# A change to a kernel

A Trainium2 kernel in Tile for eight cores. Each change is traced through the code before it is run; then its result is given, and at the end why.

## The inputs

From the reference program:

~~~python
kernel_name = 'mk_adj_preln_d1_adj_128_a03a24'
_drawn_inputs = setup_float32
def setup_float32(seed: int = 0):
    np.random.seed(seed)
    _w = jnp.asarray
    def _rec_inputs():
        import jax
        import jax.numpy as jnp
        _gk = jax.random.key(0)
        x = -0.000929 + 1 * jax.random.normal(jax.random.fold_in(_gk, 1), (8192, 128), jnp.float32)
        _a = jax.random.bernoulli(jax.random.fold_in(_gk, 2), 0.000976562, (8192, 8192))
        _a = jnp.logical_or(_a, jnp.eye(8192, dtype=bool))
        _af = _a.astype(jnp.float32)
        _af = _af * jax.random.uniform(jax.random.fold_in(_gk, 3), (8192, 8192), jnp.float32, 0.05, 1e+09)
        adj = _af
        return x, adj
    x, adj = _rec_inputs()
    def _L0_gnn_setup():
        import jax, jax.numpy as jnp
        import numpy as np
        N, F_IN, F_OUT, H = (8192, 128, 128, 4)
        NEG = -1000000000.0
        key = jax.random.key(0)
        k1, k2, k3, k4, k5 = jax.random.split(key, 5)
        x = jax.random.normal(k1, (N, F_IN), dtype=jnp.float32)
        edge = jax.random.uniform(k2, (N, N)) < 0.05
        mask = jnp.where(edge, 0.0, NEG).astype(jnp.float32)
        def xavier(k, shape, fan_in, fan_out):
            lim = float(np.sqrt(6.0 / (fan_in + fan_out)))
            return jax.random.uniform(k, shape, minval=-lim, maxval=lim, dtype=jnp.float32)
        W = xavier(k3, (H, F_IN, F_OUT), F_IN, F_OUT)
        a_src = xavier(k4, (H, F_OUT), F_OUT, 1)
        a_tgt = xavier(k5, (H, F_OUT), F_OUT, 1)
        return {'x': x, 'mask': mask, 'W': W, 'a_src': a_src, 'a_tgt': a_tgt}
    _L0_gnn_all = _L0_gnn_setup()
    _L0_gnn_in = {k: v for k, v in _L0_gnn_all.items() if k in ('W', 'a_src', 'a_tgt', )}
    del _L0_gnn_all
    return {
        "x": x,
        "adj": adj,
        "L0_gnn_W": _L0_gnn_in["W"],
        "L0_gnn_a_src": _L0_gnn_in["a_src"],
        "L0_gnn_a_tgt": _L0_gnn_in["a_tgt"],
    }
def setup_float32(seed=0):
    import zlib
    import numpy as np
    out = dict(_drawn_inputs(seed))
    spreads = {}
    factors = {}
    for name, (base, spread) in spreads.items():
        noise = np.random.default_rng([zlib.crc32(name.encode()), seed]).standard_normal(out[name].shape)
        drawn = base * np.exp(spread * noise) if base else spread * noise
        out[name] = jnp.asarray(drawn.astype(out[name].dtype))
    for name, factor in factors.items():
        out[name] = (out[name] * factor).astype(out[name].dtype)
    return out
def setup_inputs():
    return {k: jnp.asarray(v).astype(jnp.bfloat16) for k, v in setup_float32(0).items()}
~~~

## The kernel

This version passes the check below.

~~~python
from contextlib import ExitStack
from concourse import mybir, masks
import concourse.bass as bass
from concourse.kernels.custom_comms.mesh import tile_mesh_allgather_device
dt = mybir.dt
AF = mybir.ActivationFunctionType
ALU = mybir.AluOpType
AX = mybir.AxisListType
GROUPS = [list(range(8))]
NC = 8
RT = 8
H = 4
BW = 112
SW = 64
def input_shard_spec():
    rows = ("core_a", "core_b", "hbm")
    return {"x": (rows, None), "adj": (rows, None)}
def is_v(ps, c, jt, hh):
    return False
def kernel(tc, ins, outs):
    nc = tc.nc
    f32, bf, f16 = dt.float32, dt.bfloat16, dt.float16
    x, adj = ins["x"], ins["adj"]
    Wd, asd, atd = ins["L0_gnn_W"], ins["L0_gnn_a_src"], ins["L0_gnn_a_tgt"]
    out = outs[0]
    with (
        tc.sbuf_pool(name="const", bufs=1) as cp,
        tc.sbuf_pool(name="work", bufs=2) as wp,
        tc.psum_pool(name="xps", bufs=2) as xp,
        tc.psum_pool(name="accps", bufs=1) as accp,
        ExitStack() as stack,
    ):
        prostack = ExitStack()
        pr = prostack.enter_context(tc.sbuf_pool(name="pro", bufs=1))
        xj = pr.tile([128, RT, 128], bf, name="xj")
        xo = cp.tile([128, RT, 128], bf, name="xo")
        wsb = cp.tile([128, H, 128], bf, name="wsb")
        abc = pr.tile([128, 2 * H, 128], bf, name="abc")
        nc.sync.dma_start(out=xj[:], in_=x[:, :].rearrange("(b p) f -> p b f", p=128))
        nc.scalar.dma_start(out=wsb[:], in_=Wd[:, :, :].rearrange("h f o -> f h o"))
        nc.scalar.dma_start(out=abc[:, 0:H, :], in_=asd[:, :].unsqueeze(0).to_broadcast([128, H, 128]))
        nc.scalar.dma_start(out=abc[:, H:2 * H, :], in_=atd[:, :].unsqueeze(0).to_broadcast([128, H, 128]))
        nc.sync.dma_start(out=xo[:], in_=x[:, :].rearrange("(p b) f -> p b f", p=128))
        adjt = [cp.tile([128, 10, 1024], bf, name=f"adj{k}") for k in range(2)]
        def load_adj(g):
            t = adjt[g % 2]
            c = g % NC
            cols = slice(c * 1024, c * 1024 + 1024)
            for hf in range(2):
                r0 = hf * 512
                nc.sync.dma_start(
                    out=t[0:BW, hf * 5:hf * 5 + 4, :],
                    in_=adj[r0:r0 + 448, cols].rearrange("(b p) j -> p b j", p=BW),
                )
                nc.sync.dma_start(out=t[0:SW, hf * 5 + 4, :], in_=adj[r0 + 448:r0 + 512, cols])
            return t
        idf = pr.tile([128, 128], f32, name="idf")
        idb = cp.tile([128, 128], bf, name="idb")
        idh = cp.tile([128, 128], f16, name="idh")
        ones = pr.tile([128, 128], f32, name="ones")
        masks.make_identity(nc, idf[:])
        nc.vector.tensor_copy(out=idb[:], in_=idf[:])
        nc.vector.tensor_copy(out=idh[:], in_=idf[:])
        nc.vector.memset(ones[:], 1.0)
        for k in range(2):
            eng = nc.vector if k == 0 else nc.gpsimd
            eng.memset(adjt[k][SW:128, :, :], 1.0)
        aug = cp.tile([128, H, 2, 512], bf, name="aug")
        nc.gpsimd.memset(aug[:], 0.0)
        nc.gpsimd.tensor_copy(
            out=aug[0:BW, :, :, 0:448].rearrange("p h s (b k) -> p (h s) b k", b=4),
            in_=idb[0:BW, 0:BW].unsqueeze(1).unsqueeze(1).to_broadcast([BW, 2 * H, 4, BW]),
        )
        nc.gpsimd.tensor_copy(
            out=aug[0:SW, :, :, 448:512].rearrange("p h s k -> p (h s) k"),
            in_=idb[0:SW, 0:SW].unsqueeze(1).to_broadcast([SW, 2 * H, SW]),
        )
        payt = cp.tile([128, 576], f32, name="payt")
        pay0 = payt[:, 0:512].bitcast(bf)
        xs = pr.tile([128, RT], f32, name="xs")
        xc = pr.tile([128, RT, 128], f32, name="xc")
        sq = pr.tile([128, RT, 128], f32, name="sq")
        vs = pr.tile([128, RT], f32, name="vs")
        nc.vector.tensor_reduce(out=xs[:], in_=xj[:], op=ALU.add, axis=AX.X)
        nc.vector.tensor_scalar(out=xs[:], in0=xs[:], scalar1=1.0 / 128, scalar2=None, op0=ALU.mult)
        nc.vector.tensor_tensor(out=xc[:], in0=xj[:], in1=xs[:].unsqueeze(2).to_broadcast([128, RT, 128]), op=ALU.subtract)
        nc.vector.tensor_tensor(out=sq[:], in0=xc[:], in1=xc[:], op=ALU.mult)
        nc.vector.tensor_reduce(out=vs[:], in_=sq[:], op=ALU.add, axis=AX.X)
        nc.vector.tensor_scalar(out=vs[:], in0=vs[:], scalar1=1.0 / 128, scalar2=1e-5, op0=ALU.mult, op1=ALU.add)
        nc.scalar.activation(vs[:], vs[:], AF.Sqrt)
        nc.vector.reciprocal(out=vs[:], in_=vs[:])
        for b in range(RT):
            nc.vector.tensor_scalar(out=pay0[:, b * 128:b * 128 + 128], in0=xc[:, b, :], scalar1=vs[:, b:b + 1], scalar2=0.0, op0=ALU.mult, op1=ALU.max)
        prod = pr.tile([128, H, 128], f32, name="prod")
        wst = pr.tile([128, 2 * H], f32, name="wst")
        wstb = pr.tile([128, 2 * H], bf, name="wstb")
        for k in range(2):
            nc.vector.tensor_tensor(out=prod[:], in0=wsb[:], in1=abc[:, k * H:(k + 1) * H, :], op=ALU.mult)
            nc.vector.tensor_reduce(out=wst[:, k * H:(k + 1) * H], in_=prod[:], op=ALU.add, axis=AX.X)
        nc.vector.tensor_copy(out=wstb[:], in_=wst[:])
        wrep = pr.tile([128, H, 128], bf, name="wrep")
        nc.vector.tensor_copy(out=wrep[:], in_=wst[:, 0:H].unsqueeze(2).to_broadcast([128, H, 128]))
        hT = cp.tile([128, 1024], bf, name="hT")
        hTp = xp.tile([128, 1024], bf, name="X")
        for b in range(RT):
            nc.tensor.transpose(hTp[:, b * 128:b * 128 + 128], pay0[:, b * 128:b * 128 + 128], idb[:])
        nc.vector.tensor_copy(out=hT[:], in_=hTp[:])
        stp = xp.tile([128, RT, 2 * H], f32, name="X")
        for b in range(RT):
            nc.tensor.matmul(stp[:, b, :], hT[:, b * 128:b * 128 + 128], wstb[:], start=(b == 0), stop=True, skip_group_check=True)
        nc.vector.tensor_copy(out=payt[:, 512:576], in_=stp[:].rearrange("p b k -> p (b k)"))
        allt = cp.tile([128, NC, 576], f32, name="allt")
        all0 = allt[:, :, 0:512].bitcast(bf)
        tile_mesh_allgather_device(tc, allt[:], payt[:], "R p f -> S p R f", replica_groups=GROUPS)
        s08 = cp.tile([128, H, 1024], f16, name="s08")
        srow = pr.tile([1, H, 2, 512], bf, name="srow")
        for h in range(H):
            sp = xp.tile([128, 1024], f32, name="X")
            for hf in range(2):
                nc.tensor.matmul(sp[:, hf * 512:hf * 512 + 512], wrep[:, h, :], hT[:, hf * 512:hf * 512 + 512])
            nc.scalar.activation(s08[:, h, :], sp[:], AF.Copy, scale=0.8)
            nc.scalar.activation(srow[0:1, h, :, :].rearrange("p s k -> p (s k)"), sp[0:1, :], AF.Copy, scale=0.2)
        nc.scalar.dma_start(out=aug[BW:BW + 1, :, :, 0:448], in_=srow[:, :, :, 0:448])
        nc.scalar.dma_start(out=aug[SW:SW + 1, :, :, 448:512], in_=srow[:, :, :, 448:512])
        NJ = NC * RT
        stall = pr.tile([128, NJ, 2 * H], f32, name="stall")
        nc.vector.tensor_copy(
            out=stall[:].rearrange("p (r b) k -> p r (b k)", r=NC),
            in_=allt[:, :, 512:576],
        )
        smx = pr.tile([128, H], f32, name="smx")
        nc.vector.tensor_reduce(out=smx[:], in_=stall[:, :, 0:H].rearrange("p j k -> p k j"), op=ALU.max, axis=AX.X)
        smp = xp.tile([H, 128], f32, name="X")
        nc.tensor.transpose(smp[:], smx[:], idf[:])
        sm1 = pr.tile([H, 1], f32, name="sm1")
        nc.vector.tensor_reduce(out=sm1[:], in_=smp[:], op=ALU.max, axis=AX.X)
        sm2 = pr.tile([H, 128], f32, name="sm2")
        nc.vector.tensor_scalar(out=sm2[:], in0=ones[0:H, :], scalar1=sm1[:, 0:1], scalar2=None, op0=ALU.mult)
        smb = xp.tile([128, H], f32, name="X")
        nc.tensor.matmul(smb[:], sm2[:], idf[0:H, 0:H])
        smaxb = pr.tile([128, H], f32, name="smaxb")
        nc.vector.tensor_copy(out=smaxb[:], in_=smb[:])
        tcol = stall[:, :, H:2 * H]
        nthr = cp.tile([128, NJ, H], f32, name="nthr")
        nc.vector.tensor_scalar(out=nthr[:], in0=tcol, scalar1=-0.8, scalar2=None, op0=ALU.mult)
        zt = pr.tile([128, NJ, H], f32, name="zt")
        base = cp.tile([128, NJ, H], f32, name="base")
        nc.vector.tensor_tensor(out=zt[:], in0=tcol, in1=smaxb[:].unsqueeze(1).to_broadcast([128, NJ, H]), op=ALU.add)
        nc.vector.scalar_tensor_tensor(out=zt[:], in0=zt[:], scalar=0.2, in1=zt[:], op0=ALU.mult, op1=ALU.max)
        nc.vector.tensor_tensor(out=base[:], in0=tcol, in1=zt[:], op=ALU.subtract)
        prostack.close()
        wtp = stack.enter_context(tc.sbuf_pool(name="wts", bufs=17, reuse_waits="tile"))
        amax = cp.tile([128, NJ], f32, name="amax")
        bias = cp.tile([128, NJ, H], f32, name="bias")
        lsum = cp.tile([128, 2, NJ, 2], f32, name="lsum")
        racc = cp.tile([128, 1024], f32, name="racc")
        def col_max(g, t):
            c = g % NC
            t1 = wp.tile([128, 4, 1024], bf, name="t1", bufs=1)
            nc.vector.tensor_tensor(out=t1[0:BW], in0=t[0:BW, 0:4, :], in1=t[0:BW, 5:9, :], op=ALU.max)
            nc.vector.tensor_tensor(out=t1[0:BW, 0:2, :], in0=t1[0:BW, 0:2, :], in1=t1[0:BW, 2:4, :], op=ALU.max)
            nc.vector.tensor_tensor(out=t1[0:BW, 0, :], in0=t1[0:BW, 0, :], in1=t1[0:BW, 1, :], op=ALU.max)
            for k in (4, 9):
                nc.vector.tensor_tensor(out=t1[0:SW, 0, :], in0=t1[0:SW, 0, :], in1=t[0:SW, k, :], op=ALU.max)
            tp = xp.tile([128, RT, BW], bf, name="X")
            for b in range(RT):
                nc.tensor.transpose(tp[:, b, :], t1[0:BW, 0, b * 128:b * 128 + 128], idb[0:BW, 0:BW])
            js = slice(c * RT, c * RT + RT)
            nc.vector.tensor_reduce(out=amax[:, js], in_=tp[:], op=ALU.max, axis=AX.X)
            nc.vector.tensor_tensor(out=bias[:, js, :], in0=base[:, js, :], in1=amax[:, js].unsqueeze(2).to_broadcast([128, RT, H]), op=ALU.subtract)
        def tiles(ps, c, jt, t):
            j = c * RT + jt
            w = wtp.tile([128, 2, 1024], bf, name="w")
            for hh in range(2):
                h = 2 * ps + hh
                X = xp.tile([128, 1024], f32, name="X")
                v = is_v(ps, c, jt, hh)
                if not v:
                    y = wp.tile([128, 1024], f16, name="y", bufs=3)
                    nc.vector.tensor_scalar(out=y[:], in0=s08[:, h, :], scalar1=nthr[:, j, h:h + 1], scalar2=None, op0=ALU.max)
                    for hf in range(2):
                        nc.tensor.matmul(X[:, hf * 512:hf * 512 + 512], idh[:], y[:, hf * 512:hf * 512 + 512], start=True, stop=True, skip_group_check=True)
                for hf in range(2):
                    for b in range(5):
                        k, n = (BW + 1, BW) if b < 4 else (SW + 1, SW)
                        o = hf * 512 + b * BW
                        nc.tensor.matmul(
                            X[:, o:o + n], t[0:k, hf * 5 + b, jt * 128:jt * 128 + 128], aug[0:k, h, hf, b * BW:b * BW + n],
                            start=(v and b == 0), stop=True, skip_group_check=True,
                        )
                src = X
                if v:
                    src = wp.tile([128, 1024], f32, name="xv", bufs=2)
                    nc.vector.scalar_tensor_tensor(out=src[:], in0=s08[:, h, :], scalar=nthr[:, j, h:h + 1], in1=X[:], op0=ALU.max, op1=ALU.add)
                nc.scalar.activation(w[:, hh, :], src[:], AF.Exp, bias=bias[:, j, h:h + 1], accum_out=lsum[:, ps, j, hh:hh + 1])
            return w
        def exchange(ps, c):
            js = slice(c * RT, c * RT + RT)
            pay = wp.tile([128, RT, 2, 2], f32, name="pay")
            nc.vector.tensor_copy(out=pay[:, :, :, 0], in_=amax[:, js].unsqueeze(2).to_broadcast([128, RT, 2]))
            nc.vector.tensor_copy(out=pay[:, :, :, 1], in_=lsum[:, ps, js, :])
            ev = wp.tile([128, NC, RT * 4], f32, name="ev")
            tile_mesh_allgather_device(tc, ev[:], pay[:].rearrange("p a b k -> p (a b k)"), "R p f -> S p R f", replica_groups=GROUPS)
            e4 = ev[:].rearrange("p r (q k) -> p r q k", k=2)
            Q = 2 * RT
            mx = wp.tile([128, Q], f32, name="mx")
            nc.vector.tensor_reduce(out=mx[:], in_=e4[:, :, :, 0].rearrange("p r q -> p q r"), op=ALU.max, axis=AX.X)
            d = wp.tile([128, NC + 1, Q], f32, name="d")
            nc.vector.tensor_tensor(out=d[:, 0:NC, :], in0=e4[:, :, :, 0], in1=mx[:].unsqueeze(1).to_broadcast([128, NC, Q]), op=ALU.subtract)
            nc.vector.tensor_tensor(out=d[:, NC, :], in0=pay[:].rearrange("p a b k -> p (a b) k")[:, :, 0], in1=mx[:], op=ALU.subtract)
            nc.scalar.activation(d[:], d[:], AF.Exp)
            el = wp.tile([128, NC, Q], f32, name="el")
            nc.vector.tensor_tensor(out=el[:], in0=d[:, 0:NC, :], in1=e4[:, :, :, 1], op=ALU.mult)
            lg = wp.tile([128, Q], f32, name="lg")
            nc.vector.tensor_reduce(out=lg[:], in_=el[:].rearrange("p r q -> p q r"), op=ALU.add, axis=AX.X)
            nc.vector.reciprocal(out=lg[:], in_=lg[:])
            cc = wp.tile([128, RT, 2], f32, name="cc")
            nc.vector.tensor_tensor(out=cc[:].rearrange("p a b -> p (a b)"), in0=lg[:], in1=d[:, NC, :], op=ALU.mult)
            hc = wp.tile([128, RT, 2, 128], bf, name="hc")
            for jt in range(RT):
                for hh in range(2):
                    nc.vector.tensor_scalar(out=hc[:, jt, hh, :], in0=all0[:, c, jt * 128:jt * 128 + 128], scalar1=cc[:, jt, hh:hh + 1], scalar2=None, op0=ALU.mult)
            return hc
        acc = {}
        def main(g, jt, hc, w):
            ps, c = divmod(g, NC)
            if ps not in acc:
                acc[ps] = accp.tile([128, 2, 1024], f32, name="acc")
            for hh in range(2):
                for hf in range(2):
                    nc.tensor.matmul(
                        acc[ps][:, hh, hf * 512:hf * 512 + 512], hc[:, jt, hh, :], w[:, hh, hf * 512:hf * 512 + 512],
                        start=(c == 0 and jt == 0), stop=(c == NC - 1 and jt == RT - 1),
                    )
        def finish(ps):
            for hh in range(2):
                h = 2 * ps + hh
                z = wp.tile([128, 1024], bf, name="z")
                nc.vector.tensor_copy(out=z[:], in_=acc[ps][:, hh, :])
                v = xp.tile([128, RT, 128], f32, name="X")
                for b in range(RT):
                    zb = z[:].rearrange("f (p b) -> f b p", b=RT)
                    hb = hT[:].rearrange("f (p b) -> f b p", b=RT)
                    nc.tensor.matmul(v[:, b, :], zb[:, b, :], wsb[:, h, :], start=(b % 4 == 0), stop=False, skip_group_check=True)
                    nc.tensor.matmul(v[:, b, :], hb[:, b, :], idb[:], start=False, stop=True, skip_group_check=True)
                vf = v[:].rearrange("p b o -> p (b o)")
                mn = wp.tile([128, 1024], f32, name="mn", bufs=1)
                nc.vector.tensor_scalar(out=mn[:], in0=vf, scalar1=0.0, scalar2=None, op0=ALU.min)
                nc.scalar.activation(mn[:], mn[:], AF.Exp)
                if h == 0:
                    nc.vector.scalar_tensor_tensor(out=racc[:], in0=vf, scalar=0.0, in1=mn[:], op0=ALU.max, op1=ALU.add)
                else:
                    nc.vector.scalar_tensor_tensor(out=mn[:], in0=vf, scalar=0.0, in1=mn[:], op0=ALU.max, op1=ALU.add)
                    nc.vector.tensor_tensor(out=racc[:], in0=racc[:], in1=mn[:], op=ALU.add)
        G = 2 * NC
        prev = None
        for g in range(G):
            ps, c = divmod(g, NC)
            t = load_adj(g)
            if ps == 0:
                col_max(g, t)
            ws = []
            for jt in range(RT):
                if prev is not None:
                    main(g - 1, jt, prev[0], prev[1][jt])
                ws.append(tiles(ps, c, jt, t))
            hc = exchange(ps, c)
            if g == NC:
                finish(0)
            prev = (hc, ws)
        for jt in range(RT):
            main(G - 1, jt, prev[0], prev[1][jt])
        finish(1)
        stack.close()
        fp = stack.enter_context(tc.sbuf_pool(name="finp", bufs=1, reuse_waits="tile"))
        res = cp.tile([128, 1024], bf, name="res")
        nc.vector.tensor_scalar(out=racc[:], in0=racc[:], scalar1=0.25, scalar2=-1.0, op0=ALU.mult, op1=ALU.add)
        nc.vector.tensor_tensor(out=res[:], in0=racc[:], in1=xo[:].rearrange("p b f -> p (b f)"), op=ALU.add)
        fin = fp.tile([128, NC, 1024], bf, name="fin")
        tile_mesh_allgather_device(tc, fin[:], res[:], "R p f -> S p R f", replica_groups=GROUPS)
        nc.sync.dma_start(out=out[:, :].rearrange("(r p b) f -> p r (b f)", r=NC, p=128), in_=fin[:])
~~~

## The check

Each version is built for the chip and then run in the instruction-level simulator with its race detector on. The run must end, and the outputs must be finite and agree with the reference within bounds. A version can fail by a data race, a semaphore race, a deadlock, NaN or inf, wrong values, a read of memory that it has not written, or a refusal by the build. The simulator fills memory that was never written with NaN and refuses most reads of bytes that still belong to an earlier tile. Tile gives a tile its slot at its first write; tiles of one tag take their slots in the order in which the code first writes them, while other ready work may be reordered; a deadlock over slots is found when the kernel is built.

## Change 1, to the kernel above

~~~diff
--- before.py
+++ after.py
@@ -15,8 +15,11 @@
 def input_shard_spec():
     rows = ("core_a", "core_b", "hbm")
     return {"x": (rows, None), "adj": (rows, None)}
-def is_v(ps, c, jt, hh):
-    return False
+SIZES0 = (8,) * 8
+SIZES1 = (8,) * 7 + (4, 2, 2)
+LAG = 2
+def is_v(ps, j, hh):
+    return ((2 * j + hh) * 3) % 10 >= 3
 def kernel(tc, ins, outs):
     nc = tc.nc
     f32, bf, f16 = dt.float32, dt.bfloat16, dt.float16
@@ -62,9 +65,12 @@
         nc.vector.tensor_copy(out=idb[:], in_=idf[:])
         nc.vector.tensor_copy(out=idh[:], in_=idf[:])
         nc.vector.memset(ones[:], 1.0)
+        onesb = pr.tile([1, 1024], bf, name="onesb")
+        nc.vector.memset(onesb[:], 1.0)
         for k in range(2):
-            eng = nc.vector if k == 0 else nc.gpsimd
-            eng.memset(adjt[k][SW:128, :, :], 1.0)
+            nc.scalar.dma_start(out=adjt[k][BW:BW + 1, :, :], in_=onesb[:].unsqueeze(1).to_broadcast([1, 10, 1024]))
+            for q in (4, 9):
+                nc.scalar.dma_start(out=adjt[k][SW:SW + 1, q, :], in_=onesb[:])
         aug = cp.tile([128, H, 2, 512], bf, name="aug")
         nc.gpsimd.memset(aug[:], 0.0)
         nc.gpsimd.tensor_copy(
@@ -75,22 +81,25 @@
             out=aug[0:SW, :, :, 448:512].rearrange("p h s k -> p (h s) k"),
             in_=idb[0:SW, 0:SW].unsqueeze(1).to_broadcast([SW, 2 * H, SW]),
         )
-        payt = cp.tile([128, 576], f32, name="payt")
-        pay0 = payt[:, 0:512].bitcast(bf)
-        xs = pr.tile([128, RT], f32, name="xs")
-        xc = pr.tile([128, RT, 128], f32, name="xc")
-        sq = pr.tile([128, RT, 128], f32, name="sq")
-        vs = pr.tile([128, RT], f32, name="vs")
-        nc.vector.tensor_reduce(out=xs[:], in_=xj[:], op=ALU.add, axis=AX.X)
-        nc.vector.tensor_scalar(out=xs[:], in0=xs[:], scalar1=1.0 / 128, scalar2=None, op0=ALU.mult)
-        nc.vector.tensor_tensor(out=xc[:], in0=xj[:], in1=xs[:].unsqueeze(2).to_broadcast([128, RT, 128]), op=ALU.subtract)
-        nc.vector.tensor_tensor(out=sq[:], in0=xc[:], in1=xc[:], op=ALU.mult)
-        nc.vector.tensor_reduce(out=vs[:], in_=sq[:], op=ALU.add, axis=AX.X)
-        nc.vector.tensor_scalar(out=vs[:], in0=vs[:], scalar1=1.0 / 128, scalar2=1e-5, op0=ALU.mult, op1=ALU.add)
-        nc.scalar.activation(vs[:], vs[:], AF.Sqrt)
-        nc.vector.reciprocal(out=vs[:], in_=vs[:])
-        for b in range(RT):
-            nc.vector.tensor_scalar(out=pay0[:, b * 128:b * 128 + 128], in0=xc[:, b, :], scalar1=vs[:, b:b + 1], scalar2=0.0, op0=ALU.mult, op1=ALU.max)
+        hpay = cp.tile([128, 1024], bf, name="hpay")
+        stpay = cp.tile([128, 64], f32, name="stpay")
+        pay0 = hpay[:]
+        bst = pr.tile([128, RT, 6], f32, name="bst")
+        mv = pr.tile([128, RT, 2], f32, name="mv")
+        rstd = pr.tile([128, RT], f32, name="rstd")
+        hn = pr.tile([128, RT, 128], bf, name="hn")
+        for b in range(RT):
+            nc.vector.bn_stats(out=bst[:, b, :], in_=xj[:, b, :])
+        for b in range(RT):
+            nc.vector.bn_aggr(out=mv[:, b, :], in_=bst[:, b, :])
+        nc.vector.tensor_scalar(out=rstd[:], in0=mv[:, :, 1], scalar1=1e-5, scalar2=None, op0=ALU.add)
+        nc.scalar.activation(rstd[:], rstd[:], AF.Sqrt)
+        nc.vector.reciprocal(out=rstd[:], in_=rstd[:])
+        warm = pr.tile([128, 1], f32, name="warm")
+        nc.scalar.activation(warm[:], rstd[:, 0:1], AF.Exp, scale=0.0)
+        for b in range(RT):
+            nc.vector.tensor_scalar(out=hn[:, b, :], in0=xj[:, b, :], scalar1=mv[:, b, 0:1], scalar2=rstd[:, b:b + 1], op0=ALU.subtract, op1=ALU.mult)
+        nc.vector.tensor_scalar(out=pay0, in0=hn[:].rearrange("p b f -> p (b f)"), scalar1=0.0, scalar2=None, op0=ALU.max)
         prod = pr.tile([128, H, 128], f32, name="prod")
         wst = pr.tile([128, 2 * H], f32, name="wst")
         wstb = pr.tile([128, 2 * H], bf, name="wstb")
@@ -98,7 +107,7 @@
             nc.vector.tensor_tensor(out=prod[:], in0=wsb[:], in1=abc[:, k * H:(k + 1) * H, :], op=ALU.mult)
             nc.vector.tensor_reduce(out=wst[:, k * H:(k + 1) * H], in_=prod[:], op=ALU.add, axis=AX.X)
         nc.vector.tensor_copy(out=wstb[:], in_=wst[:])
-        wrep = pr.tile([128, H, 128], bf, name="wrep")
+        wrep = cp.tile([128, H, 128], bf, name="wrep")
         nc.vector.tensor_copy(out=wrep[:], in_=wst[:, 0:H].unsqueeze(2).to_broadcast([128, H, 128]))
         hT = cp.tile([128, 1024], bf, name="hT")
         hTp = xp.tile([128, 1024], bf, name="X")
@@ -108,51 +117,43 @@
         stp = xp.tile([128, RT, 2 * H], f32, name="X")
         for b in range(RT):
             nc.tensor.matmul(stp[:, b, :], hT[:, b * 128:b * 128 + 128], wstb[:], start=(b == 0), stop=True, skip_group_check=True)
-        nc.vector.tensor_copy(out=payt[:, 512:576], in_=stp[:].rearrange("p b k -> p (b k)"))
-        allt = cp.tile([128, NC, 576], f32, name="allt")
-        all0 = allt[:, :, 0:512].bitcast(bf)
-        tile_mesh_allgather_device(tc, allt[:], payt[:], "R p f -> S p R f", replica_groups=GROUPS)
+        nc.vector.tensor_copy(out=stpay[:], in_=stp[:].rearrange("p b k -> p (b k)"))
+        all0 = cp.tile([128, NC, 1024], bf, name="all0")
+        allst = cp.tile([128, NC, 64], f32, name="allst")
+        tile_mesh_allgather_device(tc, allst[:], stpay[:], "R p f -> S p R f", replica_groups=GROUPS, stream="st")
+        tile_mesh_allgather_device(tc, all0[:], hpay[:], "R p f -> S p R f", replica_groups=GROUPS, stream="h")
         s08 = cp.tile([128, H, 1024], f16, name="s08")
-        srow = pr.tile([1, H, 2, 512], bf, name="srow")
-        for h in range(H):
-            sp = xp.tile([128, 1024], f32, name="X")
-            for hf in range(2):
-                nc.tensor.matmul(sp[:, hf * 512:hf * 512 + 512], wrep[:, h, :], hT[:, hf * 512:hf * 512 + 512])
-            nc.scalar.activation(s08[:, h, :], sp[:], AF.Copy, scale=0.8)
-            nc.scalar.activation(srow[0:1, h, :, :].rearrange("p s k -> p (s k)"), sp[0:1, :], AF.Copy, scale=0.2)
-        nc.scalar.dma_start(out=aug[BW:BW + 1, :, :, 0:448], in_=srow[:, :, :, 0:448])
-        nc.scalar.dma_start(out=aug[SW:SW + 1, :, :, 448:512], in_=srow[:, :, :, 448:512])
+        smx = cp.tile([128, H], f32, name="smx")
+        srow = cp.tile([1, 2, 2, 512], bf, name="srow")
+        def score_rows(ps):
+            for h in (2 * ps, 2 * ps + 1):
+                sp = xp.tile([128, 1024], f32, name="X")
+                for hf in range(2):
+                    nc.tensor.matmul(sp[:, hf * 512:hf * 512 + 512], wrep[:, h, :], hT[:, hf * 512:hf * 512 + 512])
+                nc.scalar.activation(s08[:, h, :], sp[:], AF.Copy, scale=0.8)
+                nc.vector.tensor_scalar(out=srow[0:1, h % 2, :, :].rearrange("p s k -> p (s k)"), in0=sp[0:1, :], scalar1=0.2, scalar2=None, op0=ALU.mult)
+                nc.vector.tensor_reduce(out=smx[:, h:h + 1], in_=sp[:], op=ALU.max, axis=AX.X)
+            hs = slice(2 * ps, 2 * ps + 2)
+            nc.scalar.dma_start(out=aug[BW:BW + 1, hs, :, 0:448], in_=srow[:, :, :, 0:448])
+            nc.scalar.dma_start(out=aug[SW:SW + 1, hs, :, 448:512], in_=srow[:, :, :, 448:512])
+        score_rows(0)
         NJ = NC * RT
-        stall = pr.tile([128, NJ, 2 * H], f32, name="stall")
-        nc.vector.tensor_copy(
-            out=stall[:].rearrange("p (r b) k -> p r (b k)", r=NC),
-            in_=allt[:, :, 512:576],
-        )
-        smx = pr.tile([128, H], f32, name="smx")
-        nc.vector.tensor_reduce(out=smx[:], in_=stall[:, :, 0:H].rearrange("p j k -> p k j"), op=ALU.max, axis=AX.X)
-        smp = xp.tile([H, 128], f32, name="X")
-        nc.tensor.transpose(smp[:], smx[:], idf[:])
-        sm1 = pr.tile([H, 1], f32, name="sm1")
-        nc.vector.tensor_reduce(out=sm1[:], in_=smp[:], op=ALU.max, axis=AX.X)
-        sm2 = pr.tile([H, 128], f32, name="sm2")
-        nc.vector.tensor_scalar(out=sm2[:], in0=ones[0:H, :], scalar1=sm1[:, 0:1], scalar2=None, op0=ALU.mult)
-        smb = xp.tile([128, H], f32, name="X")
-        nc.tensor.matmul(smb[:], sm2[:], idf[0:H, 0:H])
-        smaxb = pr.tile([128, H], f32, name="smaxb")
-        nc.vector.tensor_copy(out=smaxb[:], in_=smb[:])
-        tcol = stall[:, :, H:2 * H]
         nthr = cp.tile([128, NJ, H], f32, name="nthr")
-        nc.vector.tensor_scalar(out=nthr[:], in0=tcol, scalar1=-0.8, scalar2=None, op0=ALU.mult)
-        zt = pr.tile([128, NJ, H], f32, name="zt")
         base = cp.tile([128, NJ, H], f32, name="base")
-        nc.vector.tensor_tensor(out=zt[:], in0=tcol, in1=smaxb[:].unsqueeze(1).to_broadcast([128, NJ, H]), op=ALU.add)
-        nc.vector.scalar_tensor_tensor(out=zt[:], in0=zt[:], scalar=0.2, in1=zt[:], op0=ALU.mult, op1=ALU.max)
-        nc.vector.tensor_tensor(out=base[:], in0=tcol, in1=zt[:], op=ALU.subtract)
+        def thresholds(c0, c1, ps):
+            n = (c1 - c0) * RT
+            js = slice(c0 * RT, c1 * RT)
+            hs = slice(2 * ps, 2 * ps + 2)
+            tcol = allst[:, c0:c1, :].rearrange("p r (b k) -> p (r b) k", k=2 * H)[:, :, H + 2 * ps:H + 2 * ps + 2]
+            zt = wp.tile([128, NJ, 2], f32, name="zt", bufs=1)
+            nc.vector.tensor_scalar(out=nthr[:, js, hs], in0=tcol, scalar1=-0.8, scalar2=None, op0=ALU.mult)
+            nc.vector.tensor_tensor(out=zt[:, 0:n, :], in0=tcol, in1=smx[:, hs].unsqueeze(1).to_broadcast([128, n, 2]), op=ALU.add)
+            nc.vector.scalar_tensor_tensor(out=zt[:, 0:n, :], in0=zt[:, 0:n, :], scalar=0.2, in1=zt[:, 0:n, :], op0=ALU.mult, op1=ALU.max)
+            nc.vector.tensor_tensor(out=base[:, js, hs], in0=tcol, in1=zt[:, 0:n, :], op=ALU.subtract)
+        thresholds(0, 1, 0)
         prostack.close()
         wtp = stack.enter_context(tc.sbuf_pool(name="wts", bufs=17, reuse_waits="tile"))
         amax = cp.tile([128, NJ], f32, name="amax")
-        bias = cp.tile([128, NJ, H], f32, name="bias")
-        lsum = cp.tile([128, 2, NJ, 2], f32, name="lsum")
         racc = cp.tile([128, 1024], f32, name="racc")
         def col_max(g, t):
             c = g % NC
@@ -167,17 +168,23 @@
                 nc.tensor.transpose(tp[:, b, :], t1[0:BW, 0, b * 128:b * 128 + 128], idb[0:BW, 0:BW])
             js = slice(c * RT, c * RT + RT)
             nc.vector.tensor_reduce(out=amax[:, js], in_=tp[:], op=ALU.max, axis=AX.X)
-            nc.vector.tensor_tensor(out=bias[:, js, :], in0=base[:, js, :], in1=amax[:, js].unsqueeze(2).to_broadcast([128, RT, H]), op=ALU.subtract)
-        def tiles(ps, c, jt, t):
-            j = c * RT + jt
+        def open_group(ps, j0, n):
+            js, hs = slice(j0, j0 + n), slice(2 * ps, 2 * ps + 2)
+            bias = wp.tile([128, RT, 2], f32, name="bias")
+            pay = wp.tile([128, 2, n, 2], f32, name="pay")
+            nc.vector.tensor_tensor(out=bias[:, 0:n, :], in0=base[:, js, hs], in1=amax[:, js].unsqueeze(2).to_broadcast([128, n, 2]), op=ALU.subtract)
+            nc.vector.tensor_scalar(out=pay[:, 0, 0:n, :], in0=bias[:, 0:n, :], scalar1=-1.0, scalar2=None, op0=ALU.mult)
+            return bias, pay
+        def tiles(ps, j, t, q, bias, pay):
+            jt = j % RT
             w = wtp.tile([128, 2, 1024], bf, name="w")
             for hh in range(2):
                 h = 2 * ps + hh
                 X = xp.tile([128, 1024], f32, name="X")
-                v = is_v(ps, c, jt, hh)
+                v = is_v(ps, j, hh)
                 if not v:
                     y = wp.tile([128, 1024], f16, name="y", bufs=3)
-                    nc.vector.tensor_scalar(out=y[:], in0=s08[:, h, :], scalar1=nthr[:, j, h:h + 1], scalar2=None, op0=ALU.max)
+                    nc.gpsimd.tensor_scalar(out=y[:], in0=s08[:, h, :], scalar1=60000.0, scalar2=nthr[:, j, h:h + 1], op0=ALU.min, op1=ALU.max)
                     for hf in range(2):
                         nc.tensor.matmul(X[:, hf * 512:hf * 512 + 512], idh[:], y[:, hf * 512:hf * 512 + 512], start=True, stop=True, skip_group_check=True)
                 for hf in range(2):
@@ -192,56 +199,59 @@
                 if v:
                     src = wp.tile([128, 1024], f32, name="xv", bufs=2)
                     nc.vector.scalar_tensor_tensor(out=src[:], in0=s08[:, h, :], scalar=nthr[:, j, h:h + 1], in1=X[:], op0=ALU.max, op1=ALU.add)
-                nc.scalar.activation(w[:, hh, :], src[:], AF.Exp, bias=bias[:, j, h:h + 1], accum_out=lsum[:, ps, j, hh:hh + 1])
+                nc.scalar.activation(w[:, hh, :], src[:], AF.Exp, bias=bias[:, q, hh:hh + 1], accum_out=pay[:, 1, q, hh:hh + 1])
             return w
-        def exchange(ps, c):
-            js = slice(c * RT, c * RT + RT)
-            pay = wp.tile([128, RT, 2, 2], f32, name="pay")
-            nc.vector.tensor_copy(out=pay[:, :, :, 0], in_=amax[:, js].unsqueeze(2).to_broadcast([128, RT, 2]))
-            nc.vector.tensor_copy(out=pay[:, :, :, 1], in_=lsum[:, ps, js, :])
-            ev = wp.tile([128, NC, RT * 4], f32, name="ev")
-            tile_mesh_allgather_device(tc, ev[:], pay[:].rearrange("p a b k -> p (a b k)"), "R p f -> S p R f", replica_groups=GROUPS)
-            e4 = ev[:].rearrange("p r (q k) -> p r q k", k=2)
-            Q = 2 * RT
-            mx = wp.tile([128, Q], f32, name="mx")
-            nc.vector.tensor_reduce(out=mx[:], in_=e4[:, :, :, 0].rearrange("p r q -> p q r"), op=ALU.max, axis=AX.X)
-            d = wp.tile([128, NC + 1, Q], f32, name="d")
-            nc.vector.tensor_tensor(out=d[:, 0:NC, :], in0=e4[:, :, :, 0], in1=mx[:].unsqueeze(1).to_broadcast([128, NC, Q]), op=ALU.subtract)
-            nc.vector.tensor_tensor(out=d[:, NC, :], in0=pay[:].rearrange("p a b k -> p (a b) k")[:, :, 0], in1=mx[:], op=ALU.subtract)
-            nc.scalar.activation(d[:], d[:], AF.Exp)
-            el = wp.tile([128, NC, Q], f32, name="el")
-            nc.vector.tensor_tensor(out=el[:], in0=d[:, 0:NC, :], in1=e4[:, :, :, 1], op=ALU.mult)
-            lg = wp.tile([128, Q], f32, name="lg")
-            nc.vector.tensor_reduce(out=lg[:], in_=el[:].rearrange("p r q -> p q r"), op=ALU.add, axis=AX.X)
-            nc.vector.reciprocal(out=lg[:], in_=lg[:])
-            cc = wp.tile([128, RT, 2], f32, name="cc")
-            nc.vector.tensor_tensor(out=cc[:].rearrange("p a b -> p (a b)"), in0=lg[:], in1=d[:, NC, :], op=ALU.mult)
+        def send(n, pay):
+            ev = wp.tile([128, NC, 2, n * 2], f32, name="ev")
+            tile_mesh_allgather_device(
+                tc, ev[:].rearrange("p r k q -> p r (k q)"), pay[:].rearrange("p k a b -> p (k a b)"),
+                "R p f -> S p R f", replica_groups=GROUPS, stream="l",
+            )
+            return ev
+        def receive(j0, n, pay, ev):
+            Q = 2 * n
+            mx = wp.tile([128, 2 * RT], f32, name="mx")
+            d = wp.tile([128, NC + 1, 2 * RT], f32, name="d")
+            el = wp.tile([128, NC, 2 * RT], f32, name="el")
+            lg = wp.tile([128, 2 * RT], f32, name="lg")
+            cc = wp.tile([128, 2 * RT], f32, name="cc")
             hc = wp.tile([128, RT, 2, 128], bf, name="hc")
-            for jt in range(RT):
+            nc.vector.tensor_reduce(out=mx[:, 0:Q], in_=ev[:, :, 0, 0:Q].rearrange("p r q -> p q r"), op=ALU.max, axis=AX.X)
+            nc.vector.tensor_tensor(out=d[:, 0:NC, 0:Q], in0=ev[:, :, 0, 0:Q], in1=mx[:, 0:Q].unsqueeze(1).to_broadcast([128, NC, Q]), op=ALU.subtract)
+            nc.vector.tensor_tensor(out=d[:, NC, 0:Q], in0=pay[:, 0, :, :].rearrange("p a b -> p (a b)")[:, 0:Q], in1=mx[:, 0:Q], op=ALU.subtract)
+            nc.scalar.activation(d[:, :, 0:Q], d[:, :, 0:Q], AF.Exp)
+            nc.vector.tensor_tensor(out=el[:, :, 0:Q], in0=d[:, 0:NC, 0:Q], in1=ev[:, :, 1, 0:Q], op=ALU.mult)
+            nc.vector.tensor_reduce(out=lg[:, 0:Q], in_=el[:, :, 0:Q].rearrange("p r q -> p q r"), op=ALU.add, axis=AX.X)
+            nc.vector.reciprocal(out=lg[:, 0:Q], in_=lg[:, 0:Q])
+            nc.vector.tensor_tensor(out=cc[:, 0:Q], in0=lg[:, 0:Q], in1=d[:, NC, 0:Q], op=ALU.mult)
+            for q in range(n):
+                c, jt = divmod(j0 + q, RT)
                 for hh in range(2):
-                    nc.vector.tensor_scalar(out=hc[:, jt, hh, :], in0=all0[:, c, jt * 128:jt * 128 + 128], scalar1=cc[:, jt, hh:hh + 1], scalar2=None, op0=ALU.mult)
+                    nc.gpsimd.tensor_scalar(
+                        out=hc[:, q, hh, :], in0=all0[:, c, jt * 128:jt * 128 + 128],
+                        scalar1=cc[:, 2 * q + hh:2 * q + hh + 1], scalar2=1.0, op0=ALU.mult, op1=ALU.mult,
+                    )
             return hc
         acc = {}
-        def main(g, jt, hc, w):
-            ps, c = divmod(g, NC)
+        def main(ps, j, hcq, w):
             if ps not in acc:
                 acc[ps] = accp.tile([128, 2, 1024], f32, name="acc")
             for hh in range(2):
                 for hf in range(2):
                     nc.tensor.matmul(
-                        acc[ps][:, hh, hf * 512:hf * 512 + 512], hc[:, jt, hh, :], w[:, hh, hf * 512:hf * 512 + 512],
-                        start=(c == 0 and jt == 0), stop=(c == NC - 1 and jt == RT - 1),
+                        acc[ps][:, hh, hf * 512:hf * 512 + 512], hcq[:, hh, :], w[:, hh, hf * 512:hf * 512 + 512],
+                        start=(j == 0), stop=(j == NJ - 1),
                     )
         def finish(ps):
             for hh in range(2):
                 h = 2 * ps + hh
-                z = wp.tile([128, 1024], bf, name="z")
+                z = wp.tile([128, 1024], bf, name="z", bufs=1)
                 nc.vector.tensor_copy(out=z[:], in_=acc[ps][:, hh, :])
                 v = xp.tile([128, RT, 128], f32, name="X")
                 for b in range(RT):
                     zb = z[:].rearrange("f (p b) -> f b p", b=RT)
                     hb = hT[:].rearrange("f (p b) -> f b p", b=RT)
-                    nc.tensor.matmul(v[:, b, :], zb[:, b, :], wsb[:, h, :], start=(b % 4 == 0), stop=False, skip_group_check=True)
+                    nc.tensor.matmul(v[:, b, :], zb[:, b, :], wsb[:, h, :], start=(b % 4 == 0), stop=True, skip_group_check=True)
                     nc.tensor.matmul(v[:, b, :], hb[:, b, :], idb[:], start=False, stop=True, skip_group_check=True)
                 vf = v[:].rearrange("p b o -> p (b o)")
                 mn = wp.tile([128, 1024], f32, name="mn", bufs=1)
@@ -252,24 +262,48 @@
                 else:
                     nc.vector.scalar_tensor_tensor(out=mn[:], in0=vf, scalar=0.0, in1=mn[:], op0=ALU.max, op1=ALU.add)
                     nc.vector.tensor_tensor(out=racc[:], in0=racc[:], in1=mn[:], op=ALU.add)
-        G = 2 * NC
-        prev = None
-        for g in range(G):
-            ps, c = divmod(g, NC)
-            t = load_adj(g)
-            if ps == 0:
-                col_max(g, t)
+        groups = []
+        for ps in range(2):
+            j0 = 0
+            for n in (SIZES0 if ps == 0 else SIZES1):
+                groups.append((ps, j0, n))
+                j0 += n
+        at = {0: load_adj(0), 1: load_adj(1)}
+        col_max(0, at[0])
+        todo = []
+        pend = None
+        first = True
+        for gi, (ps, j0, n) in enumerate(groups):
+            bias, pay = open_group(ps, j0, n)
             ws = []
-            for jt in range(RT):
-                if prev is not None:
-                    main(g - 1, jt, prev[0], prev[1][jt])
-                ws.append(tiles(ps, c, jt, t))
-            hc = exchange(ps, c)
-            if g == NC:
+            for q in range(n):
+                j = j0 + q
+                g = ps * NC + j // RT
+                if pend is not None and q == min(LAG, n - 1):
+                    pp, pj, pn, ppay, pev, pws = pend
+                    hc = receive(pj, pn, ppay, pev)
+                    todo += [(pp, pj + k, hc[:, k], pws[k]) for k in range(pn)]
+                    pend = None
+                rest = n - q
+                for _ in range(-(-len(todo) // rest) if q >= min(LAG, n - 1) else 0):
+                    main(*todo.pop(0))
+                ws.append(tiles(ps, j, at[g], q, bias, pay))
+                if j % RT == RT - 1 and g + 2 < 2 * NC:
+                    at[g + 2] = load_adj(g + 2)
+                if j % RT == 3 and ps == 0 and g + 1 < NC:
+                    if first:
+                        thresholds(1, NC, 0)
+                        score_rows(1)
+                        thresholds(0, NC, 1)
+                        first = False
+                    col_max(g + 1, at[g + 1])
+            if ps == 1 and j0 == 0:
                 finish(0)
-            prev = (hc, ws)
-        for jt in range(RT):
-            main(G - 1, jt, prev[0], prev[1][jt])
+            pend = (ps, j0, n, pay, send(n, pay), ws)
+        pp, pj, pn, ppay, pev, pws = pend
+        hc = receive(pj, pn, ppay, pev)
+        for k in range(pn):
+            main(pp, pj + k, hc[:, k], pws[k])
         finish(1)
         stack.close()
         fp = stack.enter_context(tc.sbuf_pool(name="finp", bufs=1, reuse_waits="tile"))
~~~

### Trace

1. Hunks in order.
 - `is_v(ps, j, hh)` becomes a real mix. `SIZES0`, `SIZES1` and `LAG` are new.
 - The `adjt` memsets become row DMAs from `onesb`.
 - `payt` splits into `hpay` and `stpay`. The norm uses `bn_stats`/`bn_aggr`.
 - `wrep`, `smx` and `srow` move to `cp`.
 - One gather becomes two, on streams "st" and "h".
 - `score_rows` and `thresholds` are split by head pair, and `smx` becomes a core-local max.
 - `bias` and `pay` become per-group `wp` tiles, and `lsum` goes.
 - `y` and `hc` move to GpSimd.
 - `exchange` splits into `send` and `receive`. `main` is indexed by j, `z` gets one buffer, and the driver loop runs over groups with `todo`.

2. Are all `adjt` bytes that get read still written? Reads are `t[0:k, hf * 5 + b, ...]` with k = 113 for b < 4 and 65 for b = 4. `load_adj` writes partitions 0..111 of slots 0-3 and 5-8, and 0..63 of slots 4 and 9. Row 112 of all ten slots comes from the first scalar DMA, and row 64 of slots 4 and 9 from the `for q in (4, 9)` DMAs. `col_max` reads only 0:112 and 0:64. Nothing unwritten is left, and later loads never touch the ones rows. The source repeat in `to_broadcast([1, 10, 1024])` is a read, and the Trainium skill's DMA page allows a source to repeat.

3. Norm. `bst` is [128, 8, 6] f32, filled for b = 0..7. `mv` holds mean and variance. `rstd` is the reciprocal of sqrt(var + 1e-5). The two pointer scalars `mv[:, b, 0:1]` and `rstd[:, b:b + 1]` are both f32, so they share a dtype, as the VectorE page requires. Rounding to bf16 before the max with 0 gives the same value as after. `warm` is written and never read, which is harmless.

4. Is a local maximum in `smx` legitimate? `wrep` repeats the weight on every output column, so all partitions of `sp` hold the same 1024 local scores, and a free-axis max is the core's own maximum. Then base = t - lrelu(t + smax_local) and bias = base - amax. The weight is exp(e - (lrelu + amax)), so its true scale is exp(lrelu + amax) = exp(-bias + t). `pay[:, 0]` carries -bias, and t of column j is equal on all cores, so it cancels against `mx`. With amax near 1e9 both bias and X round to the same grid, and `pay` is the exact negative of the bias used. The combination is right.

5. `thresholds` indexing: `allst[:, c0:c1, :]` split with k = 8 has strides 64 and 8, so (r b) merges. Offset 4 + 2·ps selects the target scores, matching `wst[:, k * H:(k + 1) * H]`. Group 0 needs base for j 0..7, given by `thresholds(0, 1, 0)`. At j = 3 `thresholds(1, NC, 0)`, `score_rows(1)` and `thresholds(0, NC, 1)` run, before `open_group(0, 8, 8)` and long before ps = 1. Nothing they read lives in `pr`: `wrep`, `hT`, `smx`, `srow` and `allst` are in `cp`, `zt` in `wp`. `srow` is rewritten for heads 2 and 3 after the first aug DMAs read it; Tile tracks that write-after-read.

6. PSUM. `xps` takes two slots of two banks and `acc` four banks, 8 in all. In a v tile, `start=(v and b == 0)` clears bank hf at b = 0, and b = 1..4 land on other columns whose bits are clear, so they overwrite. hf = 1 has its own bank, columns 512..1023. In a non-v tile the `idh` matmul starts the full bank and the rest accumulate. The vector op then takes `s08` from SBUF and one PSUM input, `X`. In `score_rows`, ScalarE and VectorE both read `sp`; Tile serializes same-bank pairs of two engines on one tensor.

7. GpSimd operands: `s08`, `nthr`, `y`, `all0`, `cc` and `hc` are all SBUF. The min with 60000.0 leaves scores unchanged, and a following max gives the old value. `scalar2=1.0` changes nothing.

8. Driver by hand. Group 0: no `pend`, eight tiles, `col_max(1)` at q = 3, `at[2]` loaded after j = 7's tiles, then `send`. Group 1: at q = 2 `receive(0, ...)` adds eight mains; rest is 6, 5, 4, 3, 2, 1, so the pops are 2, 2, 1, 1, 1, 1 and `todo` empties. Group 8 (ps = 1, j0 = 0) drains ps 0 the same way, then `finish(0)` reads acc[0]; acc[1] is first written in group 9 at q = 2. The single accumulator slot therefore has no cycle. In the tail, sizes 4, 2, 2: at (56, 4), q = 2 gives 4 + 4 pops. At (60, 2), min(LAG, 1) = 1 and four pops. At (62, 2), two pops. The final loop does j = 62 and 63, with stop at 63. The sizes sum to 64.

9. Slots. w number 8g + q reuses that of 8(g-2) + q - 1, whose main ran in group g - 1; 17 suffices, and the tail only shortens the distance in groups. `pay`, `bias`, `ev` and `hc` with two slots reuse those of group g - 2, whose last reads are in group g - 1. hc(g) is read through group g+1 and the tile after next is written in g+3. `at[g]` is refilled after its last tile is written in program order. `send(g)` does not need `receive(g)`, so cores do not wait on each other in a ring there.

10. Does `pay` have unwritten parts? Its shape is [128, 2, n, 2]; the first plane is written by `open_group`, the second by `accum_out` for q < n and both hh. The flattened order (k a b) matches `ev` as (k q).

11. Space, in bytes per partition. `cp`: xo 2048, wsb 1024, adjt 40960, idb and idh 512, aug 8192, hpay 2048, stpay 256, wrep 1024, hT 2048, all0 16384, allst 2048, s08 8192, smx 32, srow 4096, nthr and base 2048, amax 256, racc 4096, res 2048: 97312. `wp`: zt 512, t1 8192, bias 128, pay 256, y 6144, xv 8192, ev 2048, mx 128, d 1152, el 1024, lg and cc 256, hc 8192, z 2048, mn 4096: 42368. `wts`: 17 × 4096 = 69632. Total 209312 against about 208 KiB, leaving about 3,500. It fits on the printed tiles, narrowly. `pro` is smaller than `wts`, and `finp` is 16384.

12. Streams "st", "h" and "l" go to a helper whose body is left out; the repeated use of "l" with differing sizes rests on it.

13. `finish`: z with one buffer makes the second head wait for the first head's matmuls, which precede it. `stop=True` followed by `start=False` still accumulates, since the skill says the stop flag has no effect on the bits.

14. Weighing: no fault followed to the end. The remaining risks are the margin of about 3,500 bytes and the unseen helper. The riskiest new access is the read of row 112 and row 64 of `adjt`, closed by the `onesb` DMAs. The forecast is a pass.

Verdict before the run: it passes the check (chance of passing: 77 in 100).

### Result

The version passed the check.

## Why change 1 passed

A near version read memory that it had not written, or went out of bounds:

~~~text
concourse.bass_interp.WorkerFailure: Worker process crashed during simulation: 6 (exit code 1), 8 (exit code 1)
Worker 6 raised RuntimeError: Attempt to read data for sbuf tensor pay_5182 (id: 544) accessed memory that's potentially conflicting with
- pay_4548 (line 174, id: 478)
(The other workers' errors are in this exception's `raised`, and on stderr.)
~~~

From that version to this one:

~~~diff
--- before.py
+++ after.py
@@ -172,5 +172,5 @@
             js, hs = slice(j0, j0 + n), slice(2 * ps, 2 * ps + 2)
             bias = wp.tile([128, RT, 2], f32, name="bias")
-            pay = wp.tile([128, 2, RT, 2], f32, name="pay")
+            pay = wp.tile([128, 2, n, 2], f32, name="pay")
             nc.vector.tensor_tensor(out=bias[:, 0:n, :], in0=base[:, js, hs], in1=amax[:, js].unsqueeze(2).to_broadcast([128, n, 2]), op=ALU.subtract)
             nc.vector.tensor_scalar(out=pay[:, 0, 0:n, :], in0=bias[:, 0:n, :], scalar1=-1.0, scalar2=None, op0=ALU.mult)
@@ -203,5 +203,5 @@
             return w
         def send(n, pay):
-            ev = wp.tile([128, NC, 2, RT * 2], f32, name="ev")
+            ev = wp.tile([128, NC, 2, n * 2], f32, name="ev")
             tile_mesh_allgather_device(
                 tc, ev[:].rearrange("p r k q -> p r (k q)"), pay[:].rearrange("p k a b -> p (k a b)"),
~~~

`SIZES1` ends in groups of 4, 2 and 2. `open_group` writes `pay[:, 0, 0:n, :]`, and `accum_out=pay[:, 1, q, hh:hh + 1]` writes the second plane only for q below n. `send` hands over the whole tile: `pay[:].rearrange("p k a b -> p (k a b)")`. With `pay = wp.tile([128, 2, n, 2], ...)` the written and sent parts are the same: 16 floats per partition at n = 4, 8 at n = 2.

The near version allocated `RT` rows. Each partition held 32 floats, so 16 stayed unwritten at n = 4 and 24 at n = 2. Tag `pay` has two slots, so those bytes still belonged to an earlier tile. The message says so: reading `pay_5182` touched memory conflicting with `pay_4548`. Likely the reader is the gather of the 4-group, the first short one; the message names no group. Full groups of 8 write all 32 floats and do not show the fault.

The `ev` line changes with it, so that its (k q) per sender equals the payload's (k a b), 4n floats. `receive` reads only `0:Q`, so the consumer was never the trouble; the send was. The deciding rule is the check's: most reads of bytes still belonging to an earlier tile are refused, and this send's was.

On a chip. No chip run of this version is shown, and a pass in the simulator leaves that open.

The trace in hindsight. Step 10 decided it: it asked whether `pay` has unwritten parts and closed on the shape with n, which is the line the near version lacked.

Step 9 is false in "the tail only shortens the distance in groups". Tile 127 (last group, index 17) reuses the slot of tile 110, in group 13: four groups back, against two or three before. The tail lengthens it; the conclusion stands. The same step is also loose in two places that do no harm: for q = 0 the earlier w tile lies in group g - 3 and its `main` ran in group g - 2, not g - 1, and the last reads of `bias` of group g - 2 are in group g - 2 itself, since only `open_group` and `tiles` read it.

Step 1 is false in "`bias` and `pay` become per-group `wp` tiles" for `pay`, which already was one in `exchange`.

Step 11's sums recount to 209312 and a margin of about 3,500; the build accepted the space. Step 12 rested on the left-out gather helper; the pass settles its use with stream "l" and differing sizes in the simulator.

To carry over. When a change makes a group size vary, compare the part of each payload tile written for the smallest group with the part the gather reads: a send of the whole tile needs every part of it written for that group, as in a tile sized by the group.
